# A change to a kernel

A Trainium2 kernel in raw Bass. Each change is traced through the code before it is run; then its result is given, and at the end why.

## The inputs

From the reference program:

~~~python
kernel_name = 'mk_hybrid_d1_jaxref_r8_99d317'
~~~

The reference program's inputs, by name, type and shape:

~~~text
L0_attn_a_x: float32 [16, 512, 128]
L0_attn_a_qkv_w: float32 [128, 384]
L0_attn_a_qkv_b: float32 [384]
L0_attn_a_out_w: float32 [128, 128]
L0_attn_a_out_b: float32 [128]
L0_attn_b_W_in: float32 [512, 128]
L0_attn_b_W_x: float32 [40, 256]
L0_attn_b_W_dt: float32 [256, 8]
L0_attn_b_b_dt: float32 [256]
L0_attn_b_A_log: float32 [256, 16]
L0_attn_b_W_bc: float32 [32, 256]
L0_attn_b_W_zy: float32 [256, 256]
L0_attn_b_W_mix: float32 [256, 256]
L0_attn_b_D: float32 [256]
L0_attn_b_ln_gamma: float32 [256]
L0_attn_b_ln_beta: float32 [256]
L0_attn_b_W_out: float32 [128, 256]
L0_ffn_router_w: float32 [8, 128]
L0_ffn_gate_w: float32 [8, 128, 256]
L0_ffn_gate_b: float32 [8, 256]
L0_ffn_up_w: float32 [8, 128, 256]
L0_ffn_up_b: float32 [8, 256]
L0_ffn_down_w: float32 [8, 256, 128]
L0_ffn_down_b: float32 [8, 128]
~~~

## The kernel

This version passes the check below. Parts that the changes do not touch are left out, as marked.

~~~python
from contextlib import ExitStack
import numpy as np
import concourse.bass as bass
from concourse import mybir
P = 128
F32 = mybir.dt.float32
BF16 = mybir.dt.bfloat16
U32 = mybir.dt.uint32
ALU = mybir.AluOpType
ACT = mybir.ActivationFunctionType
AX = mybir.AxisListType.X
B, T, DM = 16, 512, 128
TB = T // P
NH, HD = 16, 8
HG = 4
SCALE = HD ** -0.5
PARTS = 3
SLOTS = PARTS * PARTS
QR = SLOTS * HD
BIAS = 96
K_SLOTS = ((5, 7), (1, 8), (2, 4))
QUAD = 4
NE, DF = 8, 256
FB = DF // P
DI, NS, DR = 256, 16, 8
DB = DI // P
GC = 32
NK = P // GC
NCB = DI // GC
NM = NS // NK
NG = NM * NCB
NP = NG // 2
QP = NP // NM
PROD = 8
ITERS, STEP, EPS = 8, 0.99, 1e-5
TH = T // 2
HB = TH // P
RING = (0, 1, 2, 4)
NHID = 4
PE_Z, PE_X, PE_V, PE_BC, PE_U, PE_D, PE_C = 3, 5, 7, 10, 11, 12, 15
DVE_VAR, DVE_NORM, DVE_Y, DVE_BC, DVE_BCN, DVE_DU = 3, 4, 7, 9, 10, 11
FIRST_C = 4
AHEAD = 2
MAX_AT = 3
PE_START, ACT_START = (1, 2, 3), (4, 7)
DVE_START = ((1,), (2,), (3,), (4, 5), (6,), (7,), (8,), (9,))
BATCH = 2
NB = NP // BATCH
LAG = 3
SUM_AT = (3, 6, 8, 11, 14)
LATE_AT = (1, 2, 2)
class Place:
    def __init__(self, seq, section, turn=0):
        self.seq, self.section, self.turn = seq, section, turn
class Signal:
    def __init__(self, sem, before, turn, behind, unit=1):
        self.sem, self.n, self.unit = sem, (before, turn, behind), unit
        self.seen = [0, 0, 0]
        self.total = before + ITERS * turn + behind
    def up(self, at):
        self.seen[at.section] += 1
        return self.unit
    def count(self, at, k):
        before, turn, _ = self.n
        skipped = (0, before, before + ITERS * turn)[at.section]
        value = at.seq * (self.total * self.unit) + (skipped + k) * self.unit
        return value + at.turn * (turn * self.unit) if at.section == 1 else value
    def last(self, at):
        return self.count(at, self.seen[at.section])
def hybrid_kernel(nc, t, out):
    with ExitStack() as ctx:
        sems = []
        def sb(name, shape, dt=F32):
            return ctx.enter_context(nc.sbuf_tensor(name, shape, dt))
        def signal(name, before=0, turn=0, behind=0, unit=1):
            s = Signal(ctx.enter_context(nc.semaphore(name)), before, turn, behind, unit)
            sems.append((name, s))
            return s
        ps = ctx.enter_context(nc.psum_tensor("ps", [P, 8, 512], F32))
        WEIGHTS = {
# ... lines 81 to 113 left out
        def piece(n):
            at, used[0] = used[0], used[0] + n
            assert used[0] <= NG * T
            return region[:, at:at + n]
# ... lines 118 to 125 left out
        def ring(at, n):
            return work[:, at * T:(at + n) * T].rearrange("p (k t) -> p k t", t=T)
# ... lines 128 to 152 left out
        hid = ring(2, 4).rearrange("p (e f) t -> p e f t", f=FB)
        acc = work[:, 6 * T:7 * T].rearrange("p (b c) -> p b c", b=TB)
        xT = ring(0, DB)
        yT = sb("yT", [P, DB, T + 1])
        x_mixed = sb("x_mixed", [P, TB, DI])
        skip_u = sb("skip_u", [P, 2, HB, DI])
        x_bc = sb("x_bc", [P, TB, 2 * NS])
        dtlow = sb("dtlow", [DR + 1, T])
        cT = dtlow[0:NE]
        delta = sb("delta", [P, TB, DI])
        sp = [scr[:, 1024 * k:1024 * (k + 1)] for k in range(4)]
        bcq = sb("bcq", [P, HB, 2, NS])
        bcn = sb("bcn", [P, 2, HB, 2, NS])
# ... lines 166 to 177 left out
        loaded = ctx.enter_context(nc.semaphore("loaded"))
        prepared = ctx.enter_context(nc.semaphore("prepared"))
        prep_a = ctx.enter_context(nc.semaphore("prep_a"))
        prepared_v = ctx.enter_context(nc.semaphore("prepared_v"))
        x_loaded = signal("x_loaded", 1, unit=16)
        x_free = signal("x_free", 1)
        experts_loaded = ctx.enter_context(nc.semaphore("experts_loaded"))
        out_ready = signal("out_ready", behind=1)
        stored = signal("stored", behind=1, unit=16)
        vchain = signal("vchain", 50, 12, 20)
        class Norm:
            def __init__(self, name, *n):
                self.var = signal(name + "_var", *n)
                self.std = signal(name + "_std", *n)
                self.xn = signal(name + "_xn", *(TB * k for k in n))
                self.turned = signal(name + "_turned", *n)
                self.xnT = signal(name + "_xnT", *n)
# ... lines 195 to 251 left out
        y_ready = signal("y_ready", 1, 2, 2)
        front = (2, 2, 0)
        bc_done = signal("bc_done", *front)
        ss_done = signal("ss_done", *front)
        nrm_done = signal("nrm_done", *front)
        bc_normed = signal("bc_normed", *front)
        u_done = signal("u_done", *front)
        du_done = signal("du_done", *front)
        skip_done = signal("skip_done", *front)
        c_rep = signal("c_rep", *front)
        c_copied = signal("c_copied", *front)
        filled = signal("filled", NM + 1, 2 * NM, NM - 1)
        scan = (1, 2, 1)
        b_done = signal("b_done", *(NP * n for n in scan))
        scanned = signal("scanned", *(NP * n for n in scan))
# ... lines 267 to 283 left out
        bank = lambda n: ps[:, n, :]
# ... lines 285 to 289 left out
        half6 = ps[:, 6, :].rearrange("p (b c) -> p b c", b=HB)
# ... lines 291 to 299 left out
        def _(eng):
# ... lines 301 to 308 left out
            for dst, name in ((gate_w, "gate_w"), (up_w, "up_w"), (down_w, "down_w")):
                eng.dma_start(dst[:], t[name]).then_inc(experts_loaded, 16)
            def keep_ends(at, ks):
                for p in range(NP):
                    eng.wait_ge(scanned.sem, scanned.count(at, NP * ks + p + 1))
                    eng.dma_start(
                        hend[:, 2 * p:2 * p + 2],
                        hst[:, p % NHID, :].rearrange("p (s t) -> p s t", s=2)[:, :, TH - 1],
                        allow_slow_non_contiguous=True).then_inc(ended[p % NHID].sem, ended[p % NHID].up(at))
            def loop_ends(b):
                keep_ends(Place(b, 0), 0)
                with eng.Fori(0, ITERS) as i:
                    keep_ends(Place(b, 1, i), 1)
# ... lines 322 to 341 left out
        def _(eng):
# ... lines 343 to 444 left out
            def mixture(at, coming=None):
                turn_norm(at, n_moe, blocks(4))
                eng.wait_ge(experts_loaded, 16 * 3)
                eng.wait_ge(n_moe.xnT.sem, n_moe.xnT.count(at, 1))
                for tb in range(TB):
                    mm = eng.matmul(ps[:, 5, tb * NE:(tb + 1) * NE], xnT[:, tb * P:(tb + 1) * P],
                                    w["router"][:], start=(tb == 0), stop=(tb == TB - 1))
                mm.then_inc(routed.sem, routed.up(at))
                def into(u):
                    e, f = divmod(u, FB)
                    if u >= 2:
                        eng.wait_ge(silued.sem, silued.count(at, u - 1))
                    mm = eng.matmul(bank(u % 2), gate_w[:, e, f * P:(f + 1) * P], xnT[:],
                                    start=True, stop=True)
                    mm.then_inc(gated.sem, gated.up(at))
                    if u >= 2:
                        eng.wait_ge(hidden.sem, hidden.count(at, u - 1))
                    mm = eng.matmul(bank(2 + u % 2), up_w[:, e, f * P:(f + 1) * P], xnT[:],
                                    start=True, stop=True)
                    mm.then_inc(upped.sem, upped.up(at))
                def down(e):
                    eng.wait_ge(hidden.sem, hidden.count(at, FB * (e + 1)))
                    if e >= 2:
                        eng.wait_ge(summed.sem, summed.count(at, e - 1))
                    for tb in range(TB):
                        for f in range(FB):
                            mm = eng.matmul(blocks(6 + e % 2)[:, tb, :],
                                            hid[:, e % 2, f, tb * P:(tb + 1) * P],
                                            down_w[:, e, f, :], start=(tb == 0 and f == 0),
                                            stop=(tb == TB - 1 and f == FB - 1))
                    mm.then_inc(downed.sem, downed.up(at))
                for u in range(4):
                    into(u)
                eng.wait_ge(r_comb.sem, r_comb.count(at, 1))
                for tb in range(TB):
                    mm = eng.transpose(ps[0:NE, 5, tb * P:(tb + 1) * P], rt[:, 7, tb, :], ident[:])
                mm.then_inc(c_turned.sem, c_turned.up(at))
                eng.wait_ge(comb_copied.sem, comb_copied.count(at, 1))
                for tb in range(TB):
                    mm = eng.matmul(blocks(4)[:, tb, :], cT[:, tb * P:(tb + 1) * P], down_b[:],
                                    start=(tb == 0), stop=(tb == TB - 1))
                mm.then_inc(biased.sem, biased.up(at))
                for e in range(NE):
                    down(e)
                    if e < NE - 2:
                        into(2 * e + 4)
                        into(2 * e + 5)
                    if coming is not None and e in PE_START:
                        start(coming, PE_START.index(e))
# ... lines 494 to 541 left out
            def tokens(hf, tb, shift=1):
                at = (hf * HB + tb) * P + shift
                return slice(at, at + P)
            def front_x(at, hf, kf):
                if at.section or kf:
                    eng.wait_ge(c_copied.sem, c_copied.count(at, kf))
                for tb in range(HB):
                    eng.matmul(ps[:, 7, tb * 32:(tb + 1) * 32], ident[:], x_bc[:, hf * HB + tb, :],
                               start=(tb == 0), stop=False)
                for tb in range(HB):
                    eng.matmul(half6[:, tb, :], ident[:], x_mixed[:, hf * HB + tb, :],
                               start=(tb == 0), stop=False)
            def front_bc(at, hf, kf):
                eng.wait_ge(y_ready.sem, y_ready.count(at, kf + 1 if at.section else 1))
                for tb in range(HB):
                    for h in range(DB):
                        mm = eng.matmul(ps[:, 7, tb * 32:(tb + 1) * 32], yT[:, h, tokens(hf, tb, 0)],
                                        w["w_bc"][:, h, :], start=False,
                                        stop=(tb == HB - 1 and h == DB - 1))
                mm.then_inc(bc_done.sem, bc_done.up(at))
            def front_u(at, hf, kf):
                for tb in range(HB):
                    for h in range(DB):
                        mm = eng.matmul(half6[:, tb, :], yT[:, h, tokens(hf, tb)], mix_y[:, h, :],
                                        start=False, stop=(tb == HB - 1 and h == DB - 1))
                mm.then_inc(u_done.sem, u_done.up(at))
            def front_c(at, hf, kf):
                eng.wait_ge(bc_normed.sem, bc_normed.count(at, kf + 1))
                eng.wait_ge(skip_done.sem, skip_done.count(at, kf + 1))
                for m in range(NM):
                    for tb in range(HB):
                        c = m % 2 * TH + tb * P
                        for k in range(NK):
                            n = NK * m + k
                            mm = eng.matmul(
                                ps[GC * k:GC * (k + 1), 6 + m // 2, c:c + P],
                                bcn[:, hf, tb, 1, n:n + 1].broadcast_to([P, GC]), ident[:],
                                start=(m % 2 == 0 and tb == 0), stop=(m % 2 == 1 and tb == HB - 1))
                mm.then_inc(c_rep.sem, c_rep.up(at))
            def back_d(at, hf):
                for tb in range(HB):
                    eng.matmul(half5[:, tb, :], ident[:], skip_u[:, hf, tb, :],
                               start=(tb == 0), stop=False)
            def back_z(at, hf, kb):
                eng.wait_ge(ysc_copied.sem, ysc_copied.count(at, kb + 1))
                for tb in range(HB):
                    for h in range(DB):
                        mm = eng.matmul(half5[:, tb, h * P:(h + 1) * P],
                                        yscT[:, h, tb * P:(tb + 1) * P], ident[:], start=False,
                                        stop=(tb == HB - 1 and h == DB - 1))
                mm.then_inc(z_done.sem, z_done.up(at))
            def back_v(at, hf, kb):
                eng.wait_ge(v_done.sem, v_done.count(at, kb + 1))
                for h in range(DB):
                    for tb in range(HB):
                        mm = eng.transpose(ps[:, 5, h * TH + tb * P:h * TH + (tb + 1) * P],
                                           vn[:, tb, h * P:(h + 1) * P], ident[:])
                mm.then_inc(vt_done.sem, vt_done.up(at))
            def sum_states(at, ks, j):
                eng.wait_ge(prod_done.sem, prod_done.count(at, NP * ks + BATCH * (j + 1)))
                for q in range(4):
                    p = BATCH * j + q // 2
                    mm = eng.matmul(ps[GC * q:GC * (q + 1), 3, j % 2 * TH:(j % 2 + 1) * TH],
                                    w["sel"][:], prod[:, p % PROD, q % 2 * TH:(q % 2 + 1) * TH],
                                    start=(j == 0), stop=(j == NB - 1))
                mm.then_inc(nsummed.sem, nsummed.up(at))
# ... lines 608 to 616 left out
            def scan_unit(at, hf, ks, kb, kf):
                other = 1 - hf
                follows = kb is not None
                for p in range(NP):
                    if p % QP == 0:
                        eng.wait_ge(filled.sem, filled.count(at, NM * ks + p // QP + (0 if follows else 1)))
                    if p >= 4 or follows:
                        eng.wait_ge(scanned.sem, scanned.count(at, NP * ks + p - 3))
                    scan_input(at, p)
                    if follows:
                        for k in range(LAG):
                            if p == LATE_AT[k]:
                                sum_states(at, ks - 1, NB - LAG + k)
                    if p == PE_Z and follows:
                        back_z(at, other, kb)
                    if p == PE_X and kf is not None:
                        front_x(at, other, kf)
                    if p in SUM_AT:
                        sum_states(at, ks, SUM_AT.index(p))
                    if p == PE_V and follows:
                        back_v(at, other, kb)
                    if p == PE_BC and kf is not None:
                        front_bc(at, other, kf)
                    if p == PE_U and kf is not None:
                        front_u(at, other, kf)
                    if p == PE_D:
                        if kf is None:
                            eng.wait_ge(y_ready.sem, y_ready.count(at, 1))
                            for e in range(DB):
                                gate_y(0, e)
                        back_d(at, hf)
                    if kf is None and p == PE_D - 2:
                        gate_x()
                    if p == PE_C and kf is not None:
                        front_c(at, other, kf)
                if kf is None:
                    for j in range(NB - LAG, NB):
                        sum_states(at, ks, j)
            def gate_y(hf, e):
                for h in range(DB):
                    mm = eng.matmul(ps[:, 6 + e, hf * TH:(hf + 1) * TH],
                                    w["w_zy"][:, h, e * P:(e + 1) * P],
                                    yT[:, h, hf * TH:(hf + 1) * TH],
                                    start=False, stop=(hf == 1 and h == DB - 1))
                return mm
            def gate_x():
                for e in range(DB):
                    eng.matmul(bank(6 + e), w["w_in"][:, DI + e * P:DI + (e + 1) * P], xnT[:],
                               start=True, stop=False)
            def ssm_output(at):
                eng.wait_ge(y_ready.sem, y_ready.count(at, 2))
                for e in range(DB):
                    gate_y(1, e).then_inc(z2_done.sem, z2_done.up(at))
                for h in range(DB):
                    eng.wait_ge(gy_done.sem, gy_done.count(at, h + 1))
                    for tb in range(TB):
                        mm = eng.matmul(blocks(2)[:, tb, :], gy[:, h, tb * P:(tb + 1) * P],
                                        w["w_out"][:, h, :], start=(tb == 0 and h == 0),
                                        stop=(tb == TB - 1 and h == DB - 1))
                mm.then_inc(o2_done.sem, o2_done.up(at))
# ... lines 677 to 680 left out
            with eng.Fori(0, B) as b:
# ... lines 682 to 686 left out
                with eng.Fori(0, ITERS) as i:
                    turn = Place(b, 1, i)
                    scan_unit(turn, 1, 0, 0, 0)
                    scan_unit(turn, 0, 1, 1, 1)
                at = Place(b, 2)
                scan_unit(at, 1, 0, 0, None)
                back_z(at, 1, 1)
                back_v(at, 1, 1)
                ssm_output(at)
                mixture(at, Place(b + 1, 0))
        @block.scalar
        def _(eng):
            def root(at, n):
                eng.wait_ge(n.var.sem, n.var.count(at, 1))
                eng.activation(std[:], meanvar[:, :, 1], ACT.Sqrt, bias=eps[:]
                    ).then_inc(n.std.sem, n.std.up(at))
            def copy_turned(at, n, dst, src):
                eng.wait_ge(n.turned.sem, n.turned.count(at, 1))
                eng.activation(dst, src, ACT.Copy).then_inc(n.xnT.sem, n.xnT.up(at))
            def start(at, step):
                if step == 0:
# ... lines 708 to 710 left out
                if step >= 2:
# ... lines 712 to 714 left out
                    eng.activation(qk_slots[:, 0, :, s + 1:s + 3, :],
                                   qk_slots[:, 0, :, s:s + 1, :].broadcast_to([P, TB * NH, 2, HD]),
                                   ACT.Copy).then_inc(repeated_a.sem, repeated_a.up(at))
            def attention(at):
                def copy_head(h):
                    eng.wait_ge(qk_turned.sem, qk_turned.count(at, h + 1))
                    if h == 0:
                        eng.wait_ge(heads_zero.sem, heads_zero.count(at, 1))
                    if h >= QUAD:
                        eng.wait_ge(rescored.sem, rescored.count(at, TB * (h - QUAD + 1)))
                    eng.activation(heads[0:QR, h % QUAD], turned, ACT.Copy
                                   ).then_inc(qk_copied.sem, qk_copied.up(at))
                def copy_max(h):
                    eng.wait_ge(max_turned.sem, max_turned.count(at, h + 1))
                    eng.activation(heads[BIAS:BIAS + 2, h % QUAD, 0], ps[BIAS:BIAS + 2, 6, :],
                                   ACT.Copy).then_inc(max_copied.sem, max_copied.up(at))
                def exp(h, kb):
                    eng.wait_ge(rescored.sem, rescored.count(at, TB * h + kb + 1))
                    if h >= HG and h % HG == 0:
                        eng.wait_ge(weighed.sem, weighed.count(at, h - HG + kb + 1))
                    eng.activation(probsT[:, h % HG, kb, :], bank(3 + (TB * h + kb) % 2), ACT.Exp,
                                   scale=SCALE).then_inc(exped.sem, exped.up(at))
                def copy_out(c):
                    eng.wait_ge(weighed.sem, weighed.count(at, TB * (c + 1)))
                    eng.activation(oT, bank(7), ACT.Copy).then_inc(o_copied.sem, o_copied.up(at))
                copy_head(0)
                copy_head(1)
                for h in range(NH + AHEAD + 2):
                    behind = h - AHEAD
                    for b in range(TB):
                        if b == MAX_AT and 1 <= h <= NH and h % 2 == 0:
                            copy_max(h - 1)
                        if 0 <= behind < NH:
                            exp(behind, b)
                    if behind >= HG and behind % HG == 0:
                        copy_out(behind // HG - 1)
                    if h + 2 < NH:
                        copy_head(h + 2)
                eng.wait_ge(a_turned.sem, a_turned.count(at, 1))
                eng.activation(attnT, bank(7), ACT.Copy).then_inc(a_copied.sem, a_copied.up(at))
            def mixture(at, coming=None):
                root(at, n_moe)
                copy_turned(at, n_moe, xnT[:], bank(4))
                eng.wait_ge(r_shift.sem, r_shift.count(at, 1))
                eng.activation(rt[:, 1], rt[:, 0], ACT.Exp).then_inc(r_exp.sem, r_exp.up(at))
                def silu(u):
                    e, f = divmod(u, FB)
                    eng.wait_ge(gated.sem, gated.count(at, u + 1))
                    if u >= 2:
                        eng.wait_ge(hidden.sem, hidden.count(at, u - 1))
                    eng.activation(gs[:, u % 2, :], bank(u % 2), ACT.Silu,
                                                 bias=w["gate_b"][:, e, f:f + 1]
                                                     ).then_inc(silued.sem, silued.up(at))
                for u in range(4):
                    silu(u)
                eng.wait_ge(c_turned.sem, c_turned.count(at, 1))
                eng.activation(cT, ps[0:NE, 5, :], ACT.Copy
                    ).then_inc(comb_copied.sem, comb_copied.up(at))
                for u in range(4, NE * FB):
                    silu(u)
                    if coming is not None and u in ACT_START:
                        start(coming, ACT_START.index(u))
                if coming is not None:
                    for step in range(len(ACT_START), 2 + PARTS):
                        start(coming, step)
            def ssm_inputs(at):
                root(at, n_ssm)
                copy_turned(at, n_ssm, xnT[:], bank(4))
                for h in range(DB):
                    eng.wait_ge(xT_done.sem, xT_done.count(at, h + 1))
                    eng.activation(xT[:, h, :], bank(5 + h), ACT.Copy
                        ).then_inc(xT_copied.sem, xT_copied.up(at))
                eng.wait_ge(dt_done.sem, dt_done.count(at, 1))
                eng.activation(dtlow[0:DR, :], ps[0:DR, 4, :], ACT.Copy
                    ).then_inc(dt_copied.sem, dt_copied.up(at))
                eng.wait_ge(dl_done.sem, dl_done.count(at, 1))
                eng.activation(sp[1], ps[:, 5:7, :].rearrange("p h t -> p (h t)"), ACT.Abs
                               ).then_inc(dl_abs.sem, dl_abs.up(at))
                eng.wait_ge(dl_abs.sem, dl_abs.count(at, 1))
                eng.activation(sp[1], sp[1], ACT.Exp, scale=-1.0).then_inc(dl_exp.sem, dl_exp.up(at))
                eng.wait_ge(dl_exp.sem, dl_exp.count(at, 1))
                eng.activation(sp[3], sp[1], ACT.Ln, bias=one[:]).then_inc(dl_ln.sem, dl_ln.up(at))
                eng.wait_ge(xmix_done.sem, xmix_done.count(at, 1))
                eng.activation(x_bc[:].rearrange("p b c -> p (b c)"), ps[:, 7, 0:P], ACT.Copy)
                eng.activation(x_mixed[:].rearrange("p b c -> p (b c)"),
                               ps[:, 0:2, :].rearrange("p k c -> p (k c)"), ACT.Copy
                               ).then_inc(x_mixed_a.sem, x_mixed_a.up(at))
                front_root(at, 0, 0)
                for cb in range(NCB):
                    eng.wait_ge(dl_rep.sem, dl_rep.count(at, cb + 1))
                    for m in range(NM):
                        g = NCB * m + cb
                        ins = eng.activation(da[:, :, g, :], bank(RING[cb % 4]).rearrange(
                            "p (f t) -> p f t", f=2), ACT.Exp,
                                             scale=decay[:, g:g + 1])
                    ins.then_inc(da_ready.sem, da_ready.up(at))
                    if cb == FIRST_C + 1:
                        front_c(at, 0, 0)
            def front_root(at, hf, kf):
                eng.wait_ge(ss_done.sem, ss_done.count(at, kf + 1))
                eng.activation(nrm[:], ss[:], ACT.Sqrt).then_inc(nrm_done.sem, nrm_done.up(at))
            def front_c(at, hf, kf):
                eng.wait_ge(c_rep.sem, c_rep.count(at, kf + 1))
                eng.activation(crep[:, hf].rearrange("p m t -> p (m t)"),
                               ps[:, 6:8, :].rearrange("p k c -> p (k c)"), ACT.Copy
                               ).then_inc(c_copied.sem, c_copied.up(at))
            def fill(at, hf, m, tb):
                for k in range(NK):
                    n = NK * m + k
                    ins = eng.activation(
                        scan_in[:, m, tb, :, k, :], du[:, hf, tb, :].rearrange("p (e c) -> p e c", c=GC),
                        ACT.Copy, scale=bcn[:, hf, tb, 0, n:n + 1])
                return ins
            def front_fill(at, hf, ks, kf):
                eng.wait_ge(du_done.sem, du_done.count(at, kf + 1))
                eng.wait_ge(bc_normed.sem, bc_normed.count(at, kf + 1))
                eng.wait_ge(b_done.sem, b_done.count(at, NP * ks + QP))
                fill(at, hf, 0, 0)
                fill(at, hf, 0, 1).then_inc(filled.sem, filled.up(at))
                front_c(at, hf, kf)
            def back_sum(at, hf, kb):
                eng.wait_ge(nsummed.sem, nsummed.count(at, LAG + NB * kb))
                eng.activation(yscT[:].rearrange("p h t -> p (h t)"), bank(3),
                                                 ACT.Copy).then_inc(ysc_copied.sem, ysc_copied.up(at))
            def back_keep(at, hf, kb):
                for h in range(DB):
# ... lines 841 to 843 left out
            def back_root(at, hf, kb):
                eng.wait_ge(zvar.sem, zvar.count(at, kb + 1))
                eng.activation(std[:, 0:HB], meanvar[:, 0:HB, 1], ACT.Sqrt, bias=eps[:]
                    ).then_inc(zstd.sem, zstd.up(at))
            def back_v(at, hf, kb):
                eng.wait_ge(znmr.sem, znmr.count(at, kb + 1))
                for tb in range(HB):
                    ins = eng.activation(vn[:, tb, :], half5[:, tb, :], ACT.Identity,
                                         bias=nmr[:, tb:tb + 1], scale=rstd[:, tb:tb + 1])
                ins.then_inc(v_done.sem, v_done.up(at))
            def back_last(at, hf, kb):
                eng.wait_ge(vt_done.sem, vt_done.count(at, kb + 1))
                for h in range(DB):
                    ins = eng.activation(yT[:, h, hf * TH + 1:(hf + 1) * TH + 1],
                                         ps[:, 5, h * TH:(h + 1) * TH], ACT.Identity,
                                         bias=w["beta"][:, h:h + 1], scale=w["gamma"][:, h:h + 1])
                ins.then_inc(y_ready.sem, y_ready.up(at))
            def scan_unit(at, hf, ks, kb, kf):
                other = 1 - hf
                eng.wait_ge(b_done.sem, b_done.count(at, NP * (ks - 1) + 2 * QP))
                fill(at, hf, 1, 0)
                back_sum(at, other, kb)
                fill(at, hf, 1, 1).then_inc(filled.sem, filled.up(at))
                if kf is not None:
                    back_keep(at, other, kb)
                back_root(at, other, kb)
                eng.wait_ge(b_done.sem, b_done.count(at, NP * (ks - 1) + 3 * QP))
                fill(at, hf, 2, 0)
                back_v(at, other, kb)
                fill(at, hf, 2, 1).then_inc(filled.sem, filled.up(at))
                eng.wait_ge(b_done.sem, b_done.count(at, NP * (ks - 1) + 4 * QP))
                fill(at, hf, 3, 0)
                if kf is not None:
                    front_root(at, other, kf)
                fill(at, hf, 3, 1).then_inc(filled.sem, filled.up(at))
                if kf is not None:
                    front_fill(at, other, ks, kf)
                else:
                    back_last(at, other, kb)
            def ssm_output(at):
                for e in range(DB):
                    eng.wait_ge(z2_done.sem, z2_done.count(at, e + 1))
                    eng.activation(gz[:, e, :], bank(6 + e), ACT.Silu
                                   ).then_inc(z2_silu.sem, z2_silu.up(at))
# ... lines 888 to 890 left out
            begin_with(start, 2 + PARTS)
            with eng.Fori(0, B) as b:
                at = Place(b, 0)
                attention(at)
                mixture(at)
                ssm_inputs(at)
                front_root(at, 1, 1)
                front_fill(at, 1, 0, 1)
                with eng.Fori(0, ITERS) as i:
                    turn = Place(b, 1, i)
                    scan_unit(turn, 1, 0, 0, 0)
                    scan_unit(turn, 0, 1, 1, 1)
                at = Place(b, 2)
                scan_unit(at, 1, 0, 0, None)
# ... lines 905 to 911 left out
        def _(eng):
            def hold(eng):
                holds.append(len(holds))
                eng.memset(held[:, holds[-1]:holds[-1] + 1], 0.0)
            holds = []
            def moments(at, src, done, nb=TB, vchain=vchain):
                for tb in range(nb):
                    ins = eng.bn_stats(stats[:, tb, :], src[:, tb, :])
                ins.then_inc(vchain.sem, vchain.up(at))
                eng.wait_ge(vchain.sem, vchain.last(at))
                hold(eng)
                for tb in range(nb):
                    ins = eng.bn_aggr(meanvar[:, tb, :], stats[:, tb, :])
                ins.then_inc(done.sem, done.up(at))
            def norm(at, n, src):
                moments(at, src, n.var)
                scale(at, n, src, vchain)
# ... lines 929 to 1009 left out
            def attention(at):
# ... lines 1011 to 1048 left out
                eng.tensor_tensor(x_res[:], blocks(6), x_res[:], ALU.add
                    ).then_inc(x1_ready.sem, x1_ready.up(at))
            def mixture(at, dst, ready, coming=None):
                norm(at, n_moe, x_res)
                eng.wait_ge(routed.sem, routed.count(at, 1))
# ... lines 1054 to 1139 left out
                if ready is not None:
                    eng.memset(rs[:, 0], 0.0).then_inc(ready.sem, ready.up(at))
            def ssm_inputs(at):
                norm(at, n_ssm, x_res)
                eng.memset(yT[:], 0.0).then_inc(y_ready.sem, y_ready.up(at))
                eng.wait_ge(dl_abs.sem, dl_abs.count(at, 1))
                eng.tensor_scalar(sp[0], ps[:, 5:7, :].rearrange("p h t -> p (h t)"), 0.0, None, ALU.max
                                  ).then_inc(dl_relu.sem, dl_relu.up(at))
                eng.wait_ge(dl_exp.sem, dl_exp.count(at, 1))
                eng.tensor_scalar(sp[2], sp[1], 1.0, None, ALU.add)
                flat = delta[:].rearrange("p b c -> p (b c)")
                eng.tensor_scalar(flat, sp[1], -0.5, 1.0, ALU.mult, ALU.add
                                  ).then_inc(vchain.sem, vchain.up(at))
                eng.wait_ge(vchain.sem, vchain.last(at))
                eng.scalar_tensor_tensor(out=sp[2], in0=sp[2], scalar=-1.0, in1=sp[1],
                                         op0=ALU.add, op1=ALU.subtract
                                             ).then_inc(vchain.sem, vchain.up(at))
                eng.wait_ge(vchain.sem, vchain.last(at))
                eng.tensor_tensor(sp[2], sp[2], flat, ALU.mult).then_inc(vchain.sem, vchain.up(at))
                eng.wait_ge(vchain.sem, vchain.last(at))
                eng.tensor_tensor(sp[2], sp[0], sp[2], ALU.subtract).then_inc(vchain.sem, vchain.up(at))
                eng.wait_ge(vchain.sem, vchain.last(at))
                eng.wait_ge(dl_ln.sem, dl_ln.count(at, 1))
                eng.tensor_tensor(flat, sp[2], sp[3], ALU.add).then_inc(dl_ready.sem, dl_ready.up(at))
                eng.wait_ge(dl_ready.sem, dl_ready.count(at, 1))
                front_bc(at, 0, 0)
                front_norm(at, 0, 0)
                front_du(at, 0, 0)
                eng.wait_ge(bc_normed.sem, bc_normed.count(at, 1))
                eng.wait_ge(du_done.sem, du_done.count(at, 1))
                for m in range(NM):
                    for tb in range(HB):
                        ins = eng.tensor_tensor(
                            scan_in[:, m, tb],
                            du[:, 0, tb, :].rearrange("p (e o c) -> p e o c", o=1, c=GC
                                                      ).broadcast_to([P, NCB, NK, GC]),
                            bcn[:, 0, tb, 0, NK * m:NK * (m + 1)].rearrange(
                                "p (o k u) -> p o k u", o=1, u=1).broadcast_to([P, NCB, NK, GC]),
                            ALU.mult)
                    ins.then_inc(filled.sem, filled.up(at))
            def cut_decay(at):
                eng.wait_ge(da_ready.sem, da_ready.count(at, NCB))
                eng.memset(da[:, 0, :, 0], 0.0).then_inc(da_cut.sem, da_cut.up(at))
                eng.wait_ge(da_cut.sem, da_cut.count(at, 1))
            def front_bc(at, hf, kf):
                eng.wait_ge(bc_done.sem, bc_done.count(at, kf + 1))
                both = ps[:, 7, 0:HB * 2 * NS]
                flat = bcq[:].rearrange("p b k n -> p (b k n)")
                eng.tensor_copy(flat, both).then_inc(vchain.sem, vchain.up(at))
                eng.wait_ge(vchain.sem, vchain.last(at))
                eng.tensor_tensor(flat, both, flat, ALU.mult).then_inc(vchain.sem, vchain.up(at))
                eng.wait_ge(vchain.sem, vchain.last(at))
                eng.tensor_reduce(ss[:], bcq[:].rearrange("p b k n -> p (b k) n"),
                                                 AX, ALU.add).then_inc(ss_done.sem, ss_done.up(at))
            def front_norm(at, hf, kf):
                eng.wait_ge(nrm_done.sem, nrm_done.count(at, kf + 1))
                eng.tensor_scalar(rn[:], nrm[:], EPS, None, ALU.max).then_inc(vchain.sem, vchain.up(at))
                eng.wait_ge(vchain.sem, vchain.last(at))
                eng.reciprocal(rn[:], rn[:]).then_inc(vchain.sem, vchain.up(at))
                eng.wait_ge(vchain.sem, vchain.last(at))
                eng.tensor_tensor(
                    bcn[:, hf].rearrange("p b k n -> p (b k) n"),
                    ps[:, 7, 0:HB * 2 * NS].rearrange("p (v n) -> p v n", n=NS),
                    rn[:].rearrange("p (v o) -> p v o", o=1).broadcast_to([P, HB * 2, NS]), ALU.mult
                        ).then_inc(bc_normed.sem, bc_normed.up(at))
            def front_du(at, hf, kf):
                eng.wait_ge(u_done.sem, u_done.count(at, kf + 1))
                eng.tensor_tensor(du[:, hf], half6, delta[:, hf * HB:(hf + 1) * HB, :],
                                                 ALU.mult).then_inc(du_done.sem, du_done.up(at))
                eng.tensor_tensor(
                    skip_u[:, hf], half6,
                    w["skip"][:].rearrange("p (o c) -> p o c", o=1).broadcast_to([P, HB, DI]),
                    ALU.mult).then_inc(skip_done.sem, skip_done.up(at))
            def back_var(at, hf, kb):
                eng.wait_ge(z_done.sem, z_done.count(at, kb + 1))
                moments(at, half5, zvar, HB)
            def back_norm(at, hf, kb):
                eng.wait_ge(zstd.sem, zstd.count(at, kb + 1))
                eng.reciprocal(rstd[:, 0:HB], std[:, 0:HB]).then_inc(vchain.sem, vchain.up(at))
                eng.wait_ge(vchain.sem, vchain.last(at))
                eng.scalar_tensor_tensor(
                    out=nmr[:, 0:HB], in0=meanvar[:, 0:HB, 0], scalar=-1.0, in1=rstd[:, 0:HB],
                    op0=ALU.mult, op1=ALU.mult).then_inc(znmr.sem, znmr.up(at))
            def back_y(at, hf, kb):
                eng.wait_ge(vt_done.sem, vt_done.count(at, kb + 1))
                eng.wait_ge(ytmp_done.sem, ytmp_done.count(at, kb + 1))
                for h in range(DB):
                    ins = eng.scalar_tensor_tensor(
                        out=yT[:, h, hf * TH + 1:(hf + 1) * TH + 1], in0=ps[:, 5, h * TH:(h + 1) * TH],
                        scalar=gamma_s[:, h:h + 1], in1=ytmp[:, h, :], op0=ALU.mult, op1=ALU.add)
                ins.then_inc(y_ready.sem, y_ready.up(at))
            def scan_unit(at, hf, ks, kb, kf):
                other = 1 - hf
                follows = kb is not None
                for p in range(NP):
                    eng.wait_ge(b_done.sem, b_done.count(at, NP * ks + p + 1))
                    if p >= NHID or follows:
                        eng.wait_ge(prod_done.sem, prod_done.count(at, NP * ks + p - NHID + 1))
                    end = ended[p % NHID]
                    if hf == 0:
                        if p >= NHID:
                            eng.wait_ge(end.sem, end.count(at, p // NHID))
                        eng.tensor_tensor_scan(
                            hst[:, p % NHID, :],
                            da[:, 0, 2 * p:2 * p + 2, :].rearrange("p s t -> p (s t)"),
                            bank(RING[p % 4]), 0.0, ALU.mult, ALU.add
                            ).then_inc(scanned.sem, scanned.up(at))
                    else:
                        if p < NHID:
                            eng.wait_ge(end.sem, end.count(at, 0))
                        for s in range(2):
                            half = slice(s * TH, (s + 1) * TH)
                            ins = eng.tensor_tensor_scan(
                                hst[:, p % NHID, half], da[:, 1, 2 * p + s, :],
                                ps[:, RING[p % 4], half], hend[:, 2 * p + s:2 * p + s + 1],
                                ALU.mult, ALU.add)
                        ins.then_inc(scanned.sem, scanned.up(at))
                    if follows:
                        if p == DVE_VAR:
                            back_var(at, other, kb)
                        if p == DVE_NORM:
                            back_norm(at, other, kb)
                        if p == DVE_Y and kf is not None:
                            back_y(at, other, kb)
                    if kf is not None:
                        if p == DVE_BC:
                            front_bc(at, other, kf)
                        if p == DVE_BCN:
                            front_norm(at, other, kf)
                        if p == DVE_DU:
                            front_du(at, other, kf)
            def ssm_output(at):
                for e in range(DB):
                    eng.wait_ge(z2_silu.sem, z2_silu.count(at, e + 1))
                    eng.tensor_tensor(gy[:, e, :], gz[:, e, :], yT[:, e, 1:T + 1], ALU.mult
                                      ).then_inc(gy_done.sem, gy_done.up(at))
                eng.wait_ge(o2_done.sem, o2_done.count(at, 1))
                eng.tensor_tensor(x_res[:], blocks(2), x_res[:], ALU.add
                    ).then_inc(x3_ready.sem, x3_ready.up(at))
                eng.wait_ge(x3_ready.sem, x3_ready.count(at, 1))
# ... lines 1280 to 1312 left out
                back_var(at, 1, 1)
                back_norm(at, 1, 1)
                ssm_output(at)
                mixture(at, x_out, out_ready, Place(b + 1, 0))
        @block.gpsimd
        def _(eng):
            def scan_unit(at, hf, ks, ready, follows):
                if not follows:
                    eng.wait_ge(stored.sem, stored.count(at, 1))
                    eng.wait_ge(da_cut.sem, da_cut.count(at, 1))
                for p in range(NP):
                    eng.wait_ge(scanned.sem, scanned.count(at, NP * ks + p + 1))
                    if p == 0:
                        eng.wait_ge(c_copied.sem, c_copied.count(at, ready))
                    if p % BATCH == 0 and (p >= PROD or follows):
                        eng.wait_ge(nsummed.sem, nsummed.count(
                            at, NB * ks + (p - PROD) // BATCH + 1 + (LAG if follows else 0)))
                    eng.tensor_tensor(
                        prod[:, p % PROD, :].rearrange("p (s t) -> p s t", s=2),
                        hst[:, p % NHID, :].rearrange("p (s t) -> p s t", s=2),
                        crep[:, hf, p // QP, :].rearrange("p (o t) -> p o t", o=1).broadcast_to([P, 2, TH]),
                        ALU.mult).then_inc(prod_done.sem, prod_done.up(at))
            eng.wait_ge(loaded, 16 * n_loads)
            with eng.Fori(0, B) as b:
                at = Place(b, 0)
                scan_unit(at, 0, 0, 1, False)
                with eng.Fori(0, ITERS) as i:
                    turn = Place(b, 1, i)
                    scan_unit(turn, 1, 0, 0, True)
                    scan_unit(turn, 0, 1, 1, True)
                scan_unit(Place(b, 2), 1, 0, 0, True)
        for name, s in sems:
            assert tuple(s.seen) == tuple(s.n), (name, s.seen, s.n)
def _rows(a):
    return np.ascontiguousarray(a.reshape(-1, P, a.shape[-1]).transpose(1, 0, 2))
def kernel(**inputs):
    import concourse.bacc as bacc
# ... lines 1350 to 1357 left out
    sel = np.tile(np.eye(GC, dtype=np.float32), (NK, 1))
# ... lines 1359 to 1379 left out
    for name, v in arrays.items():
        v = np.ascontiguousarray(v)
        in_map["in_" + name] = v
        tensors[name] = nc.dram_tensor("in_" + name, v.shape, F32, kind="ExternalInput").ap()
    out = nc.dram_tensor("out", (B, T, DM), F32, kind="ExternalOutput").ap()
# ... lines 1385 to 1388 left out
~~~

## The check

Each version is built for the chip and then run in the instruction-level simulator with its race detector on. The run must end, and the outputs must be finite and agree with the reference within bounds. A version can fail by a data race, a semaphore race, a deadlock, NaN or inf, wrong values, a read of memory that it has not written, or a refusal by the build. The simulator fills memory that was never written with NaN and refuses most reads of bytes that still belong to an earlier tile. The race detector takes semaphore waits and drains, with what follows from them, as order. Queue order serves between TensorE's matmuls and transposes, except in the row-tile case below; on another engine it does not order a compute instruction's write after an earlier compute instruction's read, whatever the distance. It also counts as data races, when nothing orders them, two engines on one PSUM bank and 32-partition quadrant, reads included; two matmuls from different row tiles of one tiling mode into one bank and quadrant; and two Pool instructions in which different Q7 cores both read or both write the same 16 partitions, the cores being counted from each operand's start partition. A wait on an engine's compute instruction covers its earlier compute instructions. Most reads of SBUF or PSUM bytes last written under another tensor's name are refused, padding included.

## Change 1, to the kernel above

~~~diff
--- before.py
+++ after.py
@@ -37,8 +37,9 @@
 HB = TH // P
 RING = (0, 1, 2, 4)
 NHID = 4
-PE_Z, PE_X, PE_V, PE_BC, PE_U, PE_D, PE_C = 3, 5, 7, 10, 11, 12, 15
-DVE_VAR, DVE_NORM, DVE_Y, DVE_BC, DVE_BCN, DVE_DU = 3, 4, 7, 9, 10, 11
+PE_Z, PE_X, PE_V, PE_BC, PE_U, PE_C = 3, 6, 6, 8, 9, 15
+DVE_VAR, DVE_NORM, DVE_Y, DVE_BC, DVE_BCN, DVE_DU = 3, 4, 6, 8, 9, 9
+POOL_SKIP = 9
 FIRST_C = 4
 AHEAD = 2
 MAX_AT = 3
@@ -46,9 +47,9 @@
 DVE_START = ((1,), (2,), (3,), (4, 5), (6,), (7,), (8,), (9,))
 BATCH = 2
 NB = NP // BATCH
-LAG = 3
-SUM_AT = (3, 6, 8, 11, 14)
-LATE_AT = (1, 2, 2)
+LAG = 2
+SUM_AT = (3, 6, 7, 10, 13, 15)
+LATE_AT = (0, 3)
 class Place:
     def __init__(self, seq, section, turn=0):
         self.seq, self.section, self.turn = seq, section, turn
@@ -156,6 +157,7 @@
         yT = sb("yT", [P, DB, T + 1])
         x_mixed = sb("x_mixed", [P, TB, DI])
         skip_u = sb("skip_u", [P, 2, HB, DI])
+        u_sb = sb("u_sb", [P, HB, DI])
         x_bc = sb("x_bc", [P, TB, 2 * NS])
         dtlow = sb("dtlow", [DR + 1, T])
         cT = dtlow[0:NE]
@@ -184,7 +186,7 @@
         experts_loaded = ctx.enter_context(nc.semaphore("experts_loaded"))
         out_ready = signal("out_ready", behind=1)
         stored = signal("stored", behind=1, unit=16)
-        vchain = signal("vchain", 50, 12, 20)
+        vchain = signal("vchain", 46, 8, 20)
         class Norm:
             def __init__(self, name, *n):
                 self.var = signal(name + "_var", *n)
@@ -257,6 +259,8 @@
         bc_normed = signal("bc_normed", *front)
         u_done = signal("u_done", *front)
         du_done = signal("du_done", *front)
+        sq_done = signal("sq_done", *front)
+        u_copied = signal("u_copied", *front)
         skip_done = signal("skip_done", *front)
         c_rep = signal("c_rep", *front)
         c_copied = signal("c_copied", *front)
@@ -567,7 +571,8 @@
                 mm.then_inc(u_done.sem, u_done.up(at))
             def front_c(at, hf, kf):
                 eng.wait_ge(bc_normed.sem, bc_normed.count(at, kf + 1))
-                eng.wait_ge(skip_done.sem, skip_done.count(at, kf + 1))
+                eng.wait_ge(du_done.sem, du_done.count(at, kf + 1))
+                eng.wait_ge(u_copied.sem, u_copied.count(at, kf + 1))
                 for m in range(NM):
                     for tb in range(HB):
                         c = m % 2 * TH + tb * P
@@ -578,7 +583,8 @@
                                 bcn[:, hf, tb, 1, n:n + 1].broadcast_to([P, GC]), ident[:],
                                 start=(m % 2 == 0 and tb == 0), stop=(m % 2 == 1 and tb == HB - 1))
                 mm.then_inc(c_rep.sem, c_rep.up(at))
-            def back_d(at, hf):
+            def back_d(at, hf, kb):
+                eng.wait_ge(skip_done.sem, skip_done.count(at, kb - 1))
                 for tb in range(HB):
                     eng.matmul(half5[:, tb, :], ident[:], skip_u[:, hf, tb, :],
                                start=(tb == 0), stop=False)
@@ -628,27 +634,28 @@
                             if p == LATE_AT[k]:
                                 sum_states(at, ks - 1, NB - LAG + k)
                     if p == PE_Z and follows:
+                        back_d(at, other, kb)
                         back_z(at, other, kb)
+                    if p in SUM_AT[:-1]:
+                        sum_states(at, ks, SUM_AT.index(p))
                     if p == PE_X and kf is not None:
                         front_x(at, other, kf)
-                    if p in SUM_AT:
-                        sum_states(at, ks, SUM_AT.index(p))
                     if p == PE_V and follows:
                         back_v(at, other, kb)
                     if p == PE_BC and kf is not None:
                         front_bc(at, other, kf)
                     if p == PE_U and kf is not None:
                         front_u(at, other, kf)
-                    if p == PE_D:
-                        if kf is None:
-                            eng.wait_ge(y_ready.sem, y_ready.count(at, 1))
-                            for e in range(DB):
-                                gate_y(0, e)
-                        back_d(at, hf)
-                    if kf is None and p == PE_D - 2:
+                    if kf is None and p == 10:
                         gate_x()
+                    if kf is None and p == 12:
+                        eng.wait_ge(y_ready.sem, y_ready.count(at, 1))
+                        for e in range(DB):
+                            gate_y(0, e)
                     if p == PE_C and kf is not None:
                         front_c(at, other, kf)
+                    if p == SUM_AT[-1]:
+                        sum_states(at, ks, len(SUM_AT) - 1)
                 if kf is None:
                     for j in range(NB - LAG, NB):
                         sum_states(at, ks, j)
@@ -690,6 +697,7 @@
                     scan_unit(turn, 0, 1, 1, 1)
                 at = Place(b, 2)
                 scan_unit(at, 1, 0, 0, None)
+                back_d(at, 1, 1)
                 back_z(at, 1, 1)
                 back_v(at, 1, 1)
                 ssm_output(at)
@@ -799,7 +807,9 @@
                 eng.activation(x_mixed[:].rearrange("p b c -> p (b c)"),
                                ps[:, 0:2, :].rearrange("p k c -> p (k c)"), ACT.Copy
                                ).then_inc(x_mixed_a.sem, x_mixed_a.up(at))
+                front_square(at, 0, 0)
                 front_root(at, 0, 0)
+                front_keep(at, 0, 0)
                 for cb in range(NCB):
                     eng.wait_ge(dl_rep.sem, dl_rep.count(at, cb + 1))
                     for m in range(NM):
@@ -810,6 +820,13 @@
                     ins.then_inc(da_ready.sem, da_ready.up(at))
                     if cb == FIRST_C + 1:
                         front_c(at, 0, 0)
+            def front_square(at, hf, kf):
+                eng.wait_ge(bc_done.sem, bc_done.count(at, kf + 1))
+                eng.activation(bcq[:].rearrange("p b k n -> p (b k n)"), ps[:, 7, 0:HB * 2 * NS],
+                               ACT.Square).then_inc(sq_done.sem, sq_done.up(at))
+            def front_keep(at, hf, kf):
+                eng.wait_ge(u_done.sem, u_done.count(at, kf + 1))
+                eng.activation(u_sb[:], half6, ACT.Copy).then_inc(u_copied.sem, u_copied.up(at))
             def front_root(at, hf, kf):
                 eng.wait_ge(ss_done.sem, ss_done.count(at, kf + 1))
                 eng.activation(nrm[:], ss[:], ACT.Sqrt).then_inc(nrm_done.sem, nrm_done.up(at))
@@ -874,9 +891,11 @@
                 eng.wait_ge(b_done.sem, b_done.count(at, NP * (ks - 1) + 4 * QP))
                 fill(at, hf, 3, 0)
                 if kf is not None:
+                    front_square(at, other, kf)
                     front_root(at, other, kf)
                 fill(at, hf, 3, 1).then_inc(filled.sem, filled.up(at))
                 if kf is not None:
+                    front_keep(at, other, kf)
                     front_fill(at, other, ks, kf)
                 else:
                     back_last(at, other, kb)
@@ -894,7 +913,9 @@
                 attention(at)
                 mixture(at)
                 ssm_inputs(at)
+                front_square(at, 1, 1)
                 front_root(at, 1, 1)
+                front_keep(at, 1, 1)
                 front_fill(at, 1, 0, 1)
                 with eng.Fori(0, ITERS) as i:
                     turn = Place(b, 1, i)
@@ -1182,13 +1203,7 @@
                 eng.memset(da[:, 0, :, 0], 0.0).then_inc(da_cut.sem, da_cut.up(at))
                 eng.wait_ge(da_cut.sem, da_cut.count(at, 1))
             def front_bc(at, hf, kf):
-                eng.wait_ge(bc_done.sem, bc_done.count(at, kf + 1))
-                both = ps[:, 7, 0:HB * 2 * NS]
-                flat = bcq[:].rearrange("p b k n -> p (b k n)")
-                eng.tensor_copy(flat, both).then_inc(vchain.sem, vchain.up(at))
-                eng.wait_ge(vchain.sem, vchain.last(at))
-                eng.tensor_tensor(flat, both, flat, ALU.mult).then_inc(vchain.sem, vchain.up(at))
-                eng.wait_ge(vchain.sem, vchain.last(at))
+                eng.wait_ge(sq_done.sem, sq_done.count(at, kf + 1))
                 eng.tensor_reduce(ss[:], bcq[:].rearrange("p b k n -> p (b k) n"),
                                                  AX, ALU.add).then_inc(ss_done.sem, ss_done.up(at))
             def front_norm(at, hf, kf):
@@ -1206,10 +1221,6 @@
                 eng.wait_ge(u_done.sem, u_done.count(at, kf + 1))
                 eng.tensor_tensor(du[:, hf], half6, delta[:, hf * HB:(hf + 1) * HB, :],
                                                  ALU.mult).then_inc(du_done.sem, du_done.up(at))
-                eng.tensor_tensor(
-                    skip_u[:, hf], half6,
-                    w["skip"][:].rearrange("p (o c) -> p o c", o=1).broadcast_to([P, HB, DI]),
-                    ALU.mult).then_inc(skip_done.sem, skip_done.up(at))
             def back_var(at, hf, kb):
                 eng.wait_ge(z_done.sem, z_done.count(at, kb + 1))
                 moments(at, half5, zvar, HB)
@@ -1316,7 +1327,13 @@
                 mixture(at, x_out, out_ready, Place(b + 1, 0))
         @block.gpsimd
         def _(eng):
-            def scan_unit(at, hf, ks, ready, follows):
+            def skip(at, hf, kf):
+                eng.wait_ge(u_copied.sem, u_copied.count(at, kf + 1))
+                eng.tensor_tensor(
+                    skip_u[:, hf], u_sb[:],
+                    w["skip"][:].rearrange("p (o c) -> p o c", o=1).broadcast_to([P, HB, DI]),
+                    ALU.mult).then_inc(skip_done.sem, skip_done.up(at))
+            def scan_unit(at, hf, ks, ready, follows, kf):
                 if not follows:
                     eng.wait_ge(stored.sem, stored.count(at, 1))
                     eng.wait_ge(da_cut.sem, da_cut.count(at, 1))
@@ -1332,15 +1349,18 @@
                         hst[:, p % NHID, :].rearrange("p (s t) -> p s t", s=2),
                         crep[:, hf, p // QP, :].rearrange("p (o t) -> p o t", o=1).broadcast_to([P, 2, TH]),
                         ALU.mult).then_inc(prod_done.sem, prod_done.up(at))
+                    if p == POOL_SKIP and kf is not None:
+                        skip(at, 1 - hf, kf)
             eng.wait_ge(loaded, 16 * n_loads)
             with eng.Fori(0, B) as b:
                 at = Place(b, 0)
-                scan_unit(at, 0, 0, 1, False)
+                skip(at, 0, 0)
+                scan_unit(at, 0, 0, 1, False, 1)
                 with eng.Fori(0, ITERS) as i:
                     turn = Place(b, 1, i)
-                    scan_unit(turn, 1, 0, 0, True)
-                    scan_unit(turn, 0, 1, 1, True)
-                scan_unit(Place(b, 2), 1, 0, 0, True)
+                    scan_unit(turn, 1, 0, 0, True, 0)
+                    scan_unit(turn, 0, 1, 1, True, 1)
+                scan_unit(Place(b, 2), 1, 0, 0, True, None)
         for name, s in sems:
             assert tuple(s.seen) == tuple(s.n), (name, s.seen, s.n)
 def _rows(a):
~~~

### Trace

1. The diff, hunk by hunk.
- Constants: PE_X 5→6, PE_V 7→6, PE_BC 10→8, PE_U 11→9, PE_D removed; DVE_Y 6, DVE_BC 8, DVE_BCN 9, DVE_DU 9; POOL_SKIP 9.
- LAG 3→2, SUM_AT gets six entries, LATE_AT (0, 3): `sum_states`, `prod_done`, `nsummed`, bank 3.
- New SBUF tensor `u_sb` [128, 2, 256] fp32.
- `vchain` counts (46, 8, 20).
- New signals `sq_done` and `u_copied`, counts (2, 2, 0).
- PE `front_c` waits on `du_done` and `u_copied` instead of `skip_done` (banks 6, 7).
- PE `back_d` waits on `skip_done.count(at, kb - 1)` (`skip_u`, bank 5).
- PE `scan_unit`: `back_d(other)` moves before `back_z`; sums are reordered; gates sit at p = 10 and 12.
- `back_d(at, 1, 1)` is added in section 2.
- ACT: `front_square` (bank 7 → `bcq`) and `front_keep` (`half6` → `u_sb`), called in `ssm_inputs`, `scan_unit` and the main loop.
- DVE `front_bc` loses the copy and square; `front_du` loses the skip product.
- Pool: `skip` (`u_sb` → `skip_u`), once before the first unit and at p = 9 of each unit with kf.

2. Signal counts. `front_bc` lost two `vchain` increments and runs twice in section 0 and twice per turn: 50−4 = 46, 12−4 = 8, matching the new constants. `sq_done`, `u_copied` and `skip_done` each get two in section 0 and two per turn. On PE, sums per following unit of a turn are 2 late + 6 = 8 = NB, with NP = 16. The final assert holds on the printed lines. Space: `u_sb` adds 2 KiB per partition, and the total cannot be formed. Operands are legal: Pool `skip` touches SBUF only, and ACT reads PSUM in fp32.

3. `nsummed` arithmetic with LAG = 2. Section 0 has 6 increments; a turn has 16.
- ACT `back_sum` waits `LAG + NB * kb` = 2 for kb = 0. Those are the late sums j = 6, 7, at p = 0 and p = 3.
- Pool at turn ks = 0, p = 0 waits (0−8)//2 + 1 + 2 = −1, i.e. absolute 5. That is sum j = 4 of the earlier unit, which read p = 8, 9 in slots 0, 1. This closes the slot reuse.

The declaration of `nsummed` is left out.

4. Does PE at p = 3 deadlock? The order is late sum j = 7 (increment 2), `back_d`, then `back_z` waiting on `ysc_copied`. ACT gives that after `fill(hf, 1, 0)` and `back_sum`, which needs only increment 2, already issued. Sum j = 0 (`start=True` into bank 3) follows `back_z`, so it is behind ACT's read of bank 3. At p = 0, late sum j = 6 needs `prod_done` for p = 13 of the earlier unit; Pool's waits there are on `scanned` and on older sums. At p = 15, sum j = 5 needs Pool p = 11, which follows `skip` at p = 9. That needs `u_copied`, and PE `front_c` at p = 15 needs it too. ACT gives it after `front_root`, which needs DVE's p = 8 and PE's `front_bc` at p = 8. PE p = 12 needs the `filled` of m = 3, and ACT gives it after `front_root`, whose producers are all at p ≤ 8. PE p = 13 sums j = 4, needing `prod_done` of p = 9, incremented before `skip`. DVE scan p = 14 needs Pool p = 10, behind `skip`, behind `u_done` at PE p = 9. No cycle appears.

5. The first trips through bank 6. Both reads wait on one producer, `mm.then_inc(u_done.sem, u_done.up(at))`:
- DVE `front_du`: `eng.wait_ge(u_done.sem, u_done.count(at, kf + 1))`, then `eng.tensor_tensor(du[:, hf], half6, ...)`.
- ACT `front_keep`: `eng.wait_ge(u_done.sem, u_done.count(at, kf + 1))`, then `eng.activation(u_sb[:], half6, ACT.Copy)`.

`half6` is `ps[:, 6, :]`, all four quadrants. Does anything order the two reads?

For b = 0, section 0, the ACT sequence is `front_square`, `front_root` (wait `ss_done` 1, Sqrt, `nrm_done` 1), then `front_keep` (wait `u_done` 1, read bank 6). The DVE sequence is `front_bc` (`ss_done` 1), `front_norm` (wait `nrm_done` 1, `bc_normed` 1), then `front_du` (wait `u_done` 1, read bank 6).

The latest DVE instruction ACT has observed is the `tensor_reduce`, which precedes `front_du`. The latest ACT instruction DVE has observed is the Sqrt, which precedes `front_keep`. `front_keep` has no wait on `du_done`, and `front_du` has none on `u_copied`. Could `u_done` carry the order? It precedes both reads, so it cannot order one read after the other. The next ACT wait on `du_done` is in `front_fill`, after `front_keep`.

The Trainium skill, page "PSUM — Partial Sum Buffer", states that two engines on one bank and quadrant collide, a ScalarE read against a VectorE read included. The check counts this as a data race. It is present on every schedule, in `ssm_inputs` of the first sequence. The PE caller of `front_u(at, 0, 0)` is left out, but the finding rests only on the printed ACT and DVE lines. The same pair recurs in each turn: `front_keep(other, kf)` against DVE p = 9.

6. Bank 7. ACT `front_square` reads after `bc_done`. DVE `front_norm` reads after `nrm_done`, which comes from a later ACT instruction and so covers the Square. PE `front_c` writes after `bc_normed`. `bcq` is written by ACT and read by DVE after `sq_done`; the next Square follows ACT's earlier wait on `ss_done`. These close.

7. `back_d` and `skip_u`. Section 0 gives increment 1 (hf 0) and increment 2 (hf 1).
- Turn 0, first unit, kb = 0, other = 0: the wait is 2 + (0−1) = 1, the hf 0 write.
- Second unit, kb = 1: the wait is 2, the hf 1 write.
- Turn 7, kb = 0: 2 − 1 + 14 = 15. That is the first increment of turn 6, `skip(at, 0, 0)`, since 2 + 12 + 1 = 15.
- Section 2: 18 − 1 = 17 (hf 0) and 18 (hf 1).

The indices agree. Pool's rewrite of `skip_u[:, other]` follows `u_copied`, hence `u_done` at PE p = 9, which comes after `back_d` at p = 3 in matmul order.

8. `u_sb` rewrite after Pool's read. In section 0, `front_keep(at, 1, 1)` waits `u_done` 2. PE's sums at p = 3, 6, 7 waited on `prod_done`, which comes after Pool's first `skip`, so that read is covered. Later units close the same way through `prod_done` of the following Pool unit.

9. Bank 5 write by `back_d` at p = 3. The last previous reader is DVE `back_y` at p = 6 of the earlier unit. PE has waited on `y_ready` in `front_bc` at p = 8 of that unit, which covers `back_y`.

10. Weighing. Counts, slot reuse and waits agree, and no deadlock was found. The certain fault is step 5: ACT `front_keep` and DVE `front_du` read PSUM bank 6 with no order between them, first in section 0 of b = 0. The forecast is a data race reported as a PSUM bank conflict. A space refusal is possible but unlikely.

Verdict before the run: it fails with a data race (chance of passing: 4 in 100).

### Result

The version failed with a data race.

~~~text
PsumBankConflict: PSUM bank conflict (core 0): DVE READ(ps) and the earlier Activation READ(ps) both use PSUM bank 6, partitions 0-31, and nothing orders them: the earlier instruction is Activation instruction #132 and engine DVE is only synchronized with Activation instructions through #131.
Prior Instruction I-3410 : ACT Activation wait:S[u_done]>=R[Activation_tmp_3403] out=[dt.float32@u_sb_set:[[512, 128], [1, 512]]] in=[dt.float32@ps_set+3072:[[4096, 128], [1, 512]], 0, 1, 0] func=ActivationFunctionType.Copy  update:S[u_copied]++1
Current Instruction I-4652 : DVE TensorTensor wait:S[u_done]>=R[DVE_tmp_4637] out=[dt.float32@du_set:[[1024, 128], [1, 512]]] in=[dt.float32@ps_set+3072:[[4096, 128], [1, 512]], dt.float32@delta_set:[[1024, 128], [1, 512]]] op=AluOpType.mult  update:S[du_done]++1
~~~

## Trying a fix

Step 5 found this: Activation #132, I-3410, is `front_keep`, and DVE I-4652 is `front_du`; both read bank 6, and DVE has observed Activation only through #131. A `du_done` wait in `front_keep` orders every call; `front_fill` already needs that wait afterwards.

~~~diff
--- before.py
+++ after.py
@@ -827,4 +827,5 @@
             def front_keep(at, hf, kf):
                 eng.wait_ge(u_done.sem, u_done.count(at, kf + 1))
+                eng.wait_ge(du_done.sem, du_done.count(at, kf + 1))
                 eng.activation(u_sb[:], half6, ACT.Copy).then_inc(u_copied.sem, u_copied.up(at))
             def front_root(at, hf, kf):
~~~

The `du_done` increment follows the DVE read, so the ACT copy now comes after it. `front_du` needs `u_done` and, through `front_norm`, `nrm_done`, which ACT gives before `front_keep`; Pool reaches `skip` only after the product for p = 9. No cycle appears, and no count or space changes. The remaining risk is a second fault in a left-out part, such as the first trip through banks 5 to 7. Chance of passing: 85 in 100.

The patched version passed the check.

The run confirms the order and shows no second fault, though the patched version was not run on a chip. The patch cures the race. The copy, and Pool's `skip`, now follow DVE's product; a `u_copied` wait in `front_du` could serve instead. Two statements fail for section 0: `front_keep(at, 0, 0)` in `ssm_inputs` is not followed by `front_fill`, and Pool's `skip(at, 0, 0)` precedes its first product.

## Why change 1 failed

The rule comes from the Trainium skill, page "PSUM — Partial Sum Buffer": two engines may not access one bank and quadrant at once, reads against reads included. In the original kernel DVE made both reads of `half6`, so no second engine was involved.

A chip would be harmed if the reads overlap: that page reports error status 1004 and mostly wrong data for colliding readers (not run for this kernel).

The trace in hindsight. Step 5 decided it.

Step 8 holds: for turn 0, kf = 0, the previous `skip` ran at p = 9 of the section 0 Pool unit, and PE's sum j = 0 at p = 3 waits on `prod_done` of the Pool unit that follows it, before `front_u` at p = 9. That earlier unit's own `prod_done` 14, awaited by late sum j = 6, covers the read as well.

Step 9 is false for two calls of `back_d`. Before turn 0's first unit, no `back_y` has run in that sequence: bank 5 was read in `ssm_inputs` by ACT's Abs and DVE's max, and PE's waits on `du_done` and `u_copied` in `front_c` at p = 15 cover both. Before `back_d(at, 1, 1)` in section 2, the last reader is ACT `back_last`, which the `y_ready` wait at p = 12 covers. Both calls are ordered all the same.

Step 3 rested partly on a left-out line (`nsummed`'s declaration); step 4 passed over `scan_input`. The first run got past the build, settling the space doubt and the count assert. The patched version, which keeps the change's positions and sums and adds one wait, ran to its end, which agrees with step 4's finding of no deadlock.

To carry over. When work is moved to another engine so that two engines use one PSUM bank and quadrant, check that a wait, direct or through other engines, puts one access after the other's completion; a shared wait on the producing matmul orders neither read against the other.
